# A change to a kernel

A Trainium2 kernel in raw Bass. Each change is traced through the code before it is run; then its result is given, and at the end why.

## The inputs

From the reference program:

~~~python
kernel_name = 'mk_hybrid_d1_jaxref_r8_1d3fa1'
~~~

The reference program's inputs, by name, type and shape:

~~~text
L0_attn_a_x: float32 [4, 256, 256]
L0_attn_a_Wq: float32 [256, 256]
L0_attn_a_bq: float32 [256]
L0_attn_a_Wk: float32 [256, 256]
L0_attn_a_bk: float32 [256]
L0_attn_a_Wv: float32 [256, 256]
L0_attn_a_bv: float32 [256]
L0_attn_a_Wo: float32 [256, 256]
L0_attn_a_bo: float32 [256]
L0_attn_b_w_qkvz: float32 [8192, 256]
L0_attn_b_w_ba: float32 [64, 256]
L0_attn_b_conv_w: float32 [6144, 1, 4]
L0_attn_b_A_log: float32 [32]
L0_attn_b_dt_bias: float32 [32]
L0_attn_b_norm_weight: float32 [64]
L0_attn_b_w_out: float32 [256, 2048]
L0_ffn_gate_w: float32 [16, 256]
L0_ffn_w_gate: float32 [16, 256, 176]
L0_ffn_w_up: float32 [16, 256, 176]
L0_ffn_w_down: float32 [16, 176, 256]
L0_ffn_ws_gate: float32 [256, 352]
L0_ffn_ws_up: float32 [256, 352]
L0_ffn_ws_down: float32 [352, 256]
~~~

## The kernel

This version passes the check below. Parts that the changes do not touch are left out, as marked.

~~~python
import numpy as np
import concourse.bass as bass
from concourse import mybir
from contextlib import ExitStack, contextmanager
F32 = mybir.dt.float32
BF16 = mybir.dt.bfloat16
U32 = mybir.dt.uint32
ALU = mybir.AluOpType
ACT = mybir.ActivationFunctionType
AX = mybir.AxisListType
P = 128
B, T, H = 4, 256, 256
# ... lines 13 to 18 left out
E, I, CAP = 16, 176, 128
# ... lines 20 to 24 left out
TAPS = 4
# ... lines 26 to 29 left out
def bc(ap, axis, n):
    v = ap.unsqueeze(axis)
    return v.to_broadcast([n if a == axis else s for a, s in enumerate(v.shape)])
# ... lines 33 to 42 left out
def stage_load(k, I_):
    nc = k.nc
    with semaphores(nc) as take, nc.Block() as block:
        loaded = take("common_loaded")
        @block.sync
        def _(sp):
            xs = I_["x"].rearrange("b (h p) d -> p (b h) d", p=P)
            sp.dma_start(k.X[:, :, :], xs).then_inc(loaded, 16)
# ... lines 51 to 58 left out
def stage_attention_a(k, I_):
    nc, X, ident, PS = k.nc, k.X, k.ident, k.PS
    NS = NHA
    with semaphores(nc) as take, ExitStack() as ctx:
        def sb(name, shape, dt=F32):
            return ctx.enter_context(nc.sbuf_tensor(name, shape, dt))
        def sem(name):
            return take(name)
# ... lines 67 to 126 left out
        with nc.Block() as block:
# ... lines 128 to 246 left out
            def _(dve):
# ... lines 248 to 269 left out
                for n in range(NT):
                    nc.vector.bn_stats(stats[:, n, :], X[:, n, :]).then_inc(stats_done, 1)
# ... lines 272 to 277 left out
                with dve.Fori(0, B) as i:
                    for n in range(2):
                        t = bass.ds(2 * i + n, 1)
                        nc.vector.tensor_scalar(xn[:, n, :], X[:, t, :], mv[:, t, 0], rstd[:, t],
                                                ALU.subtract, ALU.mult).then_inc(xn_done, 1)
# ... lines 283 to 287 left out
                    for n in range(2):
                        for u in range(2):
                            c0 = 2 * H + u * P
                            dst = v_pad[:, n, u, :].rearrange("p (r c) -> p r c", c=VPITCH)[:, :, 0:HSA]
                            nc.vector.tensor_tensor(
                                dst, PS[:, 2, n * H + u * P:n * H + (u + 1) * P].rearrange("p (r c) -> p r c", c=HSA),
                                b_qkv[:, c0:c0 + P].rearrange("p (r c) -> p r c", c=HSA), ALU.add).then_inc(qk_done, 1)
                    dve.wait_ge(qk_done, i * 6 + 2)
                    for n in range(2):
                        heads = qk[:, n, :].rearrange("p (a h c) -> p a h c", a=2, c=HSA)
                        for a in range(2):
                            nc.vector.tensor_tensor(
                                qk_cos[:, n, a * H:(a + 1) * H].rearrange("p (h c) -> p h c", c=HSA),
                                heads[:, a], bc(cos[:, n, a, :], 1, NHA), ALU.mult).then_inc(rope_parts, 1)
                            for e in range(2):
                                out = qk_sin[:, n, a * H:(a + 1) * H].rearrange("p (h e c) -> p h e c", e=2, c=8)
                                nc.vector.tensor_tensor(
                                    out[:, :, e, :], heads[:, a, :, (1 - e) * 8:(2 - e) * 8],
                                    bc(sin[:, n, a, e * 8:(e + 1) * 8], 1, NHA), ALU.mult).then_inc(rope_parts, 1)
# ... lines 307 to 311 left out
                    for u in range(2):
                        nc.vector.tensor_tensor(
                            kT[:, u, :, :], bc(TR[1][:, u].rearrange("p n t -> p (n t)"), 1, HPT),
                            bc(head_rows[:, :], 2, T), ALU.mult).then_inc(kT_done, 1)
# ... lines 316 to 323 left out
                    nc.vector.tensor_tensor(y[:, :, :], YB, bc(b_o[:, :], 1, 2), ALU.add).then_inc(y_done, 1)
                    dve.wait_ge(y_done, i + 1)
                    xs = X[:, bass.ds(2 * i, 2), :]
                    nc.vector.tensor_tensor(xs, xs, y[:, :, :], ALU.add).then_inc(x_done, 1)
                    dve.wait_ge(x_done, i + 1)
def stage_moe(k, I_, run, bufs, outs):
    nc, X, ident, PS = k.nc, k.X, k.ident, k.PS
    EG = 4
    with semaphores(nc) as take, ExitStack() as ctx:
        def sb(name, shape, dt=F32):
            return ctx.enter_context(nc.sbuf_tensor(f"m{run}_{name}", shape, dt))
        def sem(name):
            return take(f"m{run}_{name}")
# ... lines 337 to 362 left out
        with ExitStack() as c1:
# ... lines 364 to 405 left out
            with nc.Block() as block:
# ... lines 407 to 453 left out
                def _(dve):
                    for n in range(NT):
                        nc.vector.bn_stats(stats[:, n, :], X[:, n, :]).then_inc(stats_done, 1)
# ... lines 457 to 462 left out
                    for n in range(NT):
                        nc.vector.tensor_scalar(xn[:, n, :], X[:, n, :], mv[:, n, 0:1], rstd[:, n:n + 1],
                                                ALU.subtract, ALU.mult).then_inc(xn_done, 1)
                    nc.vector.tensor_copy(strict[:, :], k.tri_strict[:, :]).then_inc(const_ready, 1)
                    dve.wait_ge(logits_done, 1)
                    nc.vector.tensor_reduce(neg_max[:, :], LG, AX.X, ALU.max, negate=True).then_inc(step, 1)
                    dve.wait_ge(step, 1)
                    nc.vector.tensor_tensor(shifted[:, :, :], LG, bc(neg_max[:, :], 2, E), ALU.add).then_inc(step, 1)
                    dve.wait_ge(exp_done, 1)
                    nc.vector.tensor_reduce(total[:, :], ex[:, :, :], AX.X, ALU.add).then_inc(step, 1)
# ... lines 473 to 475 left out
                    nc.vector.tensor_tensor(scores[:, :, :], ex[:, :, :], bc(inv[:, :], 2, E), ALU.mult).then_inc(step, 1)
# ... lines 477 to 494 left out
                    for q in range(2):
                        nc.vector.tensor_tensor(rank_of[:, q], RK, chosen[:, q], ALU.mult).then_inc(step, 1)
                    dve.wait_ge(step, 26)
                    nc.vector.tensor_reduce(rank[:, :, :], rank_of[:, :, :, :], AX.X, ALU.add).then_inc(step, 1)
                    dve.wait_ge(step, 27)
                    nc.vector.tensor_scalar(over[:, :, :], rank[:, :, :], float(CAP), float(2 * E * CAP),
                                            ALU.is_ge, ALU.mult).then_inc(step, 1)
# ... lines 502 to 504 left out
                    nc.vector.tensor_tensor(far[:, :, :], rank[:, :, :], over[:, :, :], ALU.add).then_inc(step, 1)
# ... lines 506 to 521 left out
        with ExitStack() as c2:
# ... lines 523 to 555 left out
            with nc.Block() as block:
# ... lines 557 to 654 left out
                def _(dve):
                    with dve.Fori(0, NT * P // TH) as h:
                        for q, (c0, m) in enumerate(SHC):
                            dve.wait_ge(s_silu_done, h * NCH + q + 1)
                            nc.vector.tensor_tensor(s_h[0:m, q, :], s_gate[0:m, q % 2, :], UP[q % 2][1][0:m, :],
                                                    ALU.mult).then_inc(s_h_done, 1)
                        for n in range(2):
                            dve.wait_ge(s_y_done, h * 2 + n + 1)
                            xs = X[:, bass.ds(h * 4 + 2 * n, 2), :]
                            nc.vector.tensor_tensor(xs, xs, PS[:, 4 + n, :].rearrange("p (n d) -> p n d", n=2),
                                                    ALU.add).then_inc(s_x_done, 1)
# ... lines 666 to 675 left out
        with ExitStack() as c3:
# ... lines 677 to 680 left out
            def second(dve, n):
                dve.wait_ge(first_added, n + 1)
                nc.vector.scalar_tensor_tensor(out=X[:, n, :], in0=got[:, n, 1, :], scalar=top_w[:, n, 1:2],
                                               in1=X[:, n, :], op0=ALU.mult, op1=ALU.add)\
                    .then_inc(second_added, 1)
            with nc.Block() as block:
# ... lines 687 to 697 left out
                def _(dve):
                    for n in range(NT):
                        dve.wait_ge(gathered[n], 32)
                        nc.vector.scalar_tensor_tensor(out=X[:, n, :], in0=got[:, n, 0, :], scalar=top_w[:, n, 0:1],
                                                       in1=X[:, n, :], op0=ALU.mult, op1=ALU.add)\
# ... lines 703 to 707 left out
NG = 4
WPAIR = KC * 4 * P + 3 * TAPS
def stage_delta(k, I_):
    nc, X, ident, PS = k.nc, k.X, k.ident, k.PS
    NL = len(LEVELS)
    with semaphores(nc) as take, ExitStack() as ctx:
        def sb(name, shape, dt=F32):
            return ctx.enter_context(nc.sbuf_tensor("d_" + name, shape, dt))
        def sem(name):
            return take("d_" + name)
        xT = sb("xT", [P, KC, B * T])
# ... lines 719 to 721 left out
        pair_mask = sb("pair_mask", [P, P])
        after = sb("after", [P, P])
# ... lines 724 to 738 left out
        with ExitStack() as c1:
# ... lines 740 to 771 left out
            with nc.Block() as block:
                @block.sync
                def _(sp):
# ... lines 775 to 779 left out
                    sp.dma_start(pair_mask[:, :], I_["pair_mask"]).then_inc(setup_loaded, 16)
# ... lines 781 to 836 left out
                def _(dve):
                    for n in range(NT):
                        nc.vector.bn_stats(stats[:, n, :], X[:, n, :]).then_inc(stats_done, 1)
# ... lines 840 to 845 left out
                    for n in range(NT):
                        nc.vector.tensor_scalar(xn[:, n, :], X[:, n, :], mv[:, n, 0:1], rstd[:, n:n + 1],
                                                ALU.subtract, ALU.mult).then_inc(xn_done, 1)
                    dve.wait_ge(setup_loaded, 7 * 16)
                    nc.vector.tensor_scalar(gate_w[:, :], norm_w[:, :], 0.5, None, ALU.mult).then_inc(gate_dve, 1)
                    dve.wait_ge(gate_act, 2)
                    nc.vector.tensor_tensor(s_in[:, :, :], BA[:, :, NH:2 * NH], bc(dt_bias[:, :], 1, NT), ALU.add)\
                        .then_inc(gate_dve, 1)
                    nc.vector.tensor_scalar(beta[:, :, :].rearrange("p h n -> p n h"), half_tanh[:, :, :], 0.5, 0.5,
                                            ALU.mult, ALU.add).then_inc(gate_dve, 1)
                    dve.wait_ge(gate_act, 5)
                    dve.wait_ge(gate_dve, 3)
                    nc.vector.scalar_tensor_tensor(out=soft[:, :, :], in0=s_in[:, :, :], scalar=0.0,
                                                   in1=s_ln[:, :, :], op0=ALU.max, op1=ALU.add).then_inc(gate_dve, 1)
                    dve.wait_ge(gate_dve, 4)
                    nc.vector.scalar_tensor_tensor(out=g[:, :, :].rearrange("p h n -> p n h"), in0=soft[:, :, :],
                                                   scalar=-1.0, in1=bc(exp_a[:, :], 1, NT), op0=ALU.mult,
                                                   op1=ALU.mult).then_inc(gate_dve, 1)
        pad = sb("pad", [P, 3, B, PADT])
        conv = sb("conv", [P, 3, B, T])
# ... lines 866 to 872 left out
        k_rest = sb("k_rest", [P, 2, B, P])
        v_tok = sb("v_tok", [P, 2, NT, P])
        qkT = sb("qkT", [P, 2, NT, 2, P])
        g_tri = sb("g_tri", [P, NG, B, P])
        decay = sb("decay", [P, NG, B, P])
        decay_incl = sb("decay_incl", [P, NG, B, P])
        LT = sb("LT", [P, NG, B, P])
        AT = sb("AT", [P, NG, B, P])
        TT = sb("TT", [P, NG, B, P])
        TN = sb("TN", [P, NG, B, P])
        joined = sb("joined", [P, NG, B, P])
        rows_of = sb("rows_of", [P, NG, B, D])
        u = sb("u", [P, NG, B, D])
        state = sb("state", [P, B, D])
        seen = sb("seen", [P, 2, B, 2, D])
        resid = sb("resid", [P, 2, B, D])
        o_tok = sb("o_tok", [P, NT, P])
        o_square = sb("o_square", [P, NT, P])
        o_sum = sb("o_sum", [P, 2 * NT])
# ... lines 892 to 894 left out
        oT = sb("oT", [P, B * T])
        pads_zero = sem("pads_zero")
        proj_done = sem("proj_done")
        pad_done = sem("pad_done")
        z_in_psum = sem("z_in_psum")
        z_tanh_done = sem("z_tanh_done")
        w_gated_done = sem("w_gated_done")
        conv_step = [sem(f"conv_step{j}") for j in range(3)]
# ... lines 903 to 913 left out
        decay_in_psum = sem("decay_in_psum")
        decay_done = sem("decay_done")
        masked_done = sem("masked_done")
# ... lines 917 to 922 stand in the diff
        TN_done = sem("TN_done")
        join_in_psum = sem("join_in_psum")
        joined_done = sem("joined_done")
# ... lines 926 to 938 left out
        o_tok_done = sem("o_tok_done")
        o_square_done = sem("o_square_done")
        o_sum_done = sem("o_sum_done")
# ... lines 942 to 953 left out
        with nc.Block() as block:
            @block.sync
            def _(sp):
                def load_pair(p, slot):
                    sp.dma_start(w_pair[:, slot, :].unsqueeze(1), w_src(p)).then_inc(w_loaded[slot], 16)
                load_pair(0, 0)
                load_pair(1, 1)
                sp.dma_start(w_out[:, :].unsqueeze(1), wo_src(0)).then_inc(wo_loaded, 16)
# ... lines 962 to 970 stand in the diff
                sp.wait_ge(w_gated_done, NP - 1)
                sp.dma_start(w_out[:, :].unsqueeze(1), wo_src(NP - 1)).then_inc(wo_loaded, 16)
            @block.tensor
            def _(pe):
                def pairs_to(n):
                    return min(n, NP) if isinstance(n, int) else n
                def project(p, par, m):
# ... lines 978 to 982 left out
                    else:
                        pe.wait_ge(pad_done, p * 6 + m - 3)
# ... lines 985 to 990 left out
                def after_qkT(p, m):
                    if not (isinstance(p, int) and p == 0):
                        pe.wait_ge(qkT_done, (p - 1) * 4 + [3, 4, 1, 2][m])
                def project_z(p, par, m):
                    for n in range(4 * m, 4 * m + 4):
# ... lines 996 to 1002 stand in the diff
                    last.then_inc(z_in_psum, 1)
                def to_tokens(p, m):
                    j, half = m // 2, m % 2
# ... lines 1006 to 1012 stand in the diff
                            pe.wait_ge(x_done, (p - 2) * 4 + m + 1)
                    else:
# ... lines 1015 to 1028 left out
                def decays(p, q):
                    pe.wait_ge(g_tri_done, p * NG + q + 1)
                    if q == 0:
                        pe.wait_ge(pad_done, pairs_to(p + 2) * 6)
                        pe.wait_ge(z_tanh_done, p * 2 + 2)
                    pe.matmul(PS[:, q, :], after[:, :], g_tri[:, q, :, :].rearrange("p b t -> p (b t)"),
                              start=True, stop=True).then_inc(decay_in_psum, 1)
                def products_of(p, par, m):
# ... lines 1037 to 1046 left out
                        rows = qkT[hd * D:(hd + 1) * D, par, n, :, :]
                        last = pe.matmul(PS[:, m % 4, e * 2 * P:(e + 1) * 2 * P], rows[:, 0, :],
                                         rows.rearrange("p a t -> p (a t)"), start=True, stop=True)
# ... lines 1050 to 1077 stand in the diff
                                else:
                                    to_channels(p + 1, q - 2)
                        for q in range(NG):
                            pe.wait_ge(joined_done, (p * NL + lv) * NG + q + 1)
                            for b in range(B):
# ... lines 1083 to 1088 stand in the diff
                            for q in range(NG):
                                turn(p, lv + 1, q)
                def solve_first(q, right):
                    for b in range(B):
                        to = slice(0, P) if b == 0 else LOW
                        last = pe.matmul(G[q][to, b, LOW], TT[LOW, q, b, to], right(b)[LOW], start=True, stop=True)
                    last.then_inc(first_in_psum, 1)
                def carry(p, q, nth):
                    pe.wait_ge(first_done, p * NG + nth + 1)
                    for b in range(B):
                        to = slice(0, P) if b == 0 else HIGH
                        last = pe.matmul(G[q][to, b, HIGH], LT[LOW, q, b, to], rows_of[LOW, q, b, :],
                                         start=True, stop=True)
                    last.then_inc(carry_in_psum, 1)
                def solve_last(p, q, nth):
                    pe.wait_ge(less_done, p * NG + nth + 1)
                    for b in range(B):
                        of = slice(0, P) if b == 0 else HIGH
                        last = pe.matmul(G[q][HIGH, b, LOW], TT[of, q, b, HIGH], rows_of[of, q, b, :],
                                         start=True, stop=True)
                    last.then_inc(u_in_psum, 1)
                def out_rows(q):
                    for b in range(B):
                        last = pe.matmul(G[q][:, b, 0:D], AT[:, q, b, :], u[:, q, b, :], start=True, stop=True)
                    last.then_inc(o_in_psum, 1)
                def recur(p, par, ahead2, ahead):
# ... lines 1115 to 1121 left out
                    if ahead:
# ... lines 1123 to 1131 left out
                    for hd in range(2):
# ... lines 1133 to 1135 left out
                        for b in range(B):
# ... lines 1137 to 1142 left out
                    for hd in range(2):
                        q = 2 * hd + 1
                        pe.wait_ge(state_done, p * 2 + hd + 1)
                        for b in range(B):
# ... lines 1147 to 1161 left out
                    if ahead:
                        for m in range(2):
                            project_z(p + 1, 1 - par, m)
# ... lines 1165 to 1169 left out
                def turn_out(p, m):
                    if m == 0:
                        pe.wait_ge(AT_done, pairs_to(p + 2) * 2 * NG)
                    pe.wait_ge(o_out_done, p * 2 + m + 1)
                    for n in range(4 * m, 4 * m + 4):
                        last = pe.transpose(PS[:, m, n % 4 * P:(n % 4 + 1) * P], o_out[:, n, :], ident[:, :])
                    last.then_inc(oT_in_psum, 1)
                def project_out(p, m):
                    if m == 0:
                        pe.wait_ge(w_gated_done, p + 1)
                        pe.wait_ge(oT_done, p * 2 + 2)
                    for n in (2 * m, 2 * m + 1):
                        last = pe.matmul(PS[:, m, n % 2 * H:(n % 2 + 1) * H], oT[:, n * P:(n + 1) * P],
                                         w_gated[:, :], start=True, stop=True)
                    last.then_inc(y_in_psum, 1)
                def products(p, par):
                    for m in range(2 * NG):
                        products_of(p, par, m)
                def pair(p, par, ahead2=True, ahead=True, behind=True):
                    invert(p, par, ahead, behind)
                    recur(p, par, ahead2, ahead)
                    if ahead:
# ... lines 1192 to 1205 stand in the diff
                pair(0, 0, behind=False)
                with pe.Fori(0, NP // 2 - 2) as i:
                    pair(2 * i + 1, 1)
# ... lines 1209 to 1211 left out
                pair(NP - 1, 1, ahead2=False, ahead=False)
                for m in range(2):
                    turn_out(NP - 1, m)
                for m in range(4):
                    project_out(NP - 1, m)
            @block.scalar
            def _(act):
                def copy_projected(p, m):
                    j, half = m // 2, m % 2
                    if m % 2 == 0 and not (isinstance(p, int) and p == 0):
                        act.wait_ge(conv_step[j], p * TAPS)
                    act.wait_ge(proj_done, p * 6 + m + 1)
                    nc.scalar.copy(pad[:, j, 2 * half:2 * half + 2, TAPS - 1:PADT],
                                   PS[:, m % 4, :].rearrange("p (b t) -> p b t", b=2)).then_inc(pad_done, 1)
                def tanh_z(p, par, m):
                    act.wait_ge(z_in_psum, p * 2 + m + 1)
                    nc.scalar.activation(z_tanh[:, par, 4 * m:4 * m + 4, :], four(2 + m), ACT.Tanh, scale=0.5)\
                        .then_inc(z_tanh_done, 1)
                def square_of(p, m):
                    act.wait_ge(tok_in_psum, p * 6 + m + 1)
                    if not (isinstance(p, int) and p == 0 and m < 2):
# ... lines 1233 to 1242 left out
                def first_tap(p, par, j):
                    w0 = KC * 4 * P + j * TAPS + TAPS - 1
                    if not (isinstance(p, int) and p == 0):
                        act.wait_ge(tok_in_psum, (p - 1) * 6 + 2 * j + 2)
                    act.wait_ge(pad_done, p * 6 + 2 * j + 2)
                    nc.scalar.activation(conv[:, j], pad[:, j, :, TAPS - 1:TAPS - 1 + T], ACT.Copy,
                                         scale=w_pair[:, par, w0:w0 + 1]).then_inc(conv_step[j], 1)
# ... lines 1250 to 1252 left out
                def invert(p, par, ahead, behind):
                    for lv in range(NL):
                        for q in range(NG):
                            act.wait_ge(TN_in_psum, (p * NL + lv) * NG + q + 1)
# ... lines 1257 to 1263 stand in the diff
                                square_of(p + 1, 2 * (lv - 2) + m)
                        if ahead and lv == 4:
                            for m in range(2):
# ... lines 1267 to 1272 left out
                def recur(p, par, ahead2, ahead):
# ... lines 1274 to 1278 left out
                    if ahead:
# ... lines 1280 to 1295 left out
                    if ahead:
                        for m in range(2):
                            tanh_z(p + 1, 1 - par, m)
                        for q in range(NG):
                            exp_decay(p + 1, q)
                    act.wait_ge(o_tok_done, p * NG + NG)
                    nc.scalar.activation(o_square[:, :, :], o_tok[:, :, :], ACT.Square,
                                         scale=float(D) ** -0.5).then_inc(o_square_done, 1)
# ... lines 1304 to 1307 left out
                def pair(p, par, ahead2=True, ahead=True, behind=True):
                    invert(p, par, ahead, behind)
                    recur(p, par, ahead2, ahead)
                act.wait_ge(pads_zero, 1)
                for m in range(6):
# ... lines 1313 to 1320 stand in the diff
                    copy_v(0, 0, m)
                for m in range(4):
# ... lines 1323 to 1328 stand in the diff
                with act.Fori(0, NP // 2 - 2) as i:
                    pair(2 * i + 1, 1)
                    pair(2 * i + 2, 0)
                pair(NP - 3, 1)
                pair(NP - 2, 0, ahead2=False)
                pair(NP - 1, 1, ahead2=False, ahead=False)
                copy_oT(NP - 1)
            @block.vector
            def _(dve):
                def conv_tap(p, par, j, step):
                    tap = TAPS - 1 - step
                    w0 = KC * 4 * P + j * TAPS + tap
                    dve.wait_ge(conv_step[j], p * TAPS + step)
                    nc.vector.scalar_tensor_tensor(
                        out=conv[:, j], in0=pad[:, j, :, tap:tap + T], scalar=w_pair[:, par, w0:w0 + 1],
                        in1=conv[:, j], op0=ALU.mult, op1=ALU.add).then_inc(conv_step[j], 1)
                def lengths(p, m):
                    dve.wait_ge(square_done, p * 4 + m + 1)
                    nc.vector.tensor_reduce(ssum[:, m, :], square[:, m % 2].rearrange("p n (h d) -> p (n h) d", h=2),
                                            AX.X, ALU.add).then_inc(ssum_done, 1)
                def unit(p, m):
                    dve.wait_ge(rnorm_done, p * 4 + m + 1)
                    nc.vector.tensor_tensor(
                        qk_tok[:, m // 2, 4 * (m % 2):4 * (m % 2) + 4, :].rearrange("p n (h d) -> p (n h) d", h=2),
                        PS[:, m, :].rearrange("p (a d) -> p a d", d=D), bc(rnorm[:, m, :], 2, D),
                        ALU.mult).then_inc(qk_tok_done, 1)
                def weigh_products(p, m):
                    q, pairb = m // 2, m % 2
                    hd, ch = q // 2, q % 2
                    dve.wait_ge(kk_in_psum, p * 2 * NG + m + 1)
                    dve.wait_ge(masked_done, p * NG + q + 1)
                    prod = PS[:, m % 4, :].rearrange("p (e a t) -> p e a t", e=2, a=2)
                    for e in range(2):
                        b = 2 * pairb + e
                        bt = beta[:, bass.ds(2 * p + hd, 1), 2 * b + ch]
                        nc.vector.scalar_tensor_tensor(out=LT[:, q, b, :], in0=prod[:, e, 0, :], scalar=bt,
                                                       in1=decay[:, q, b, :], op0=ALU.mult,
                                                       op1=ALU.mult).then_inc(LT_done, 1)
# ... lines 1367 to 1398 stand in the diff
                    dve.wait_ge(carry_in_psum, p * NG + nth + 1)
                    nc.vector.tensor_tensor(rows_of[HIGH, q], right, G[q][HIGH, :, HIGH], ALU.subtract)\
                        .then_inc(less_done, 1)
                def scale_u(p, hd, ch):
                    dve.wait_ge(u_in_psum, p * NG + 2 * ch + hd + 1)
                    nc.vector.tensor_tensor(u[:, 2 * hd + ch], G[2 * hd + ch][:, :, 0:D], by_head(beta, p, hd, ch),
                                            ALU.mult).then_inc(u_done, 1)
                def recur(p, par):
# ... lines 1407 to 1411 left out
                    for hd in range(2):
                        dve.wait_ge(o_in_psum, p * NG + hd + 1)
                        nc.vector.tensor_copy(o_tok[:, 0:NT:2, heads[hd]], G[2 * hd][:, :, 0:D])\
                            .then_inc(o_tok_done, 1)
                    for hd in range(2):
                        dve.wait_ge(seen_in_psum, p * 2 + hd + 1)
                        dec = bc(grow[:, bass.ds(2 * p + hd, 1), 1:NT:2].rearrange("p o n -> p (o n)"), 2, 2 * D)
                        nc.vector.tensor_tensor(seen[:, hd].rearrange("p b a d -> p b (a d)"), G[2 * hd + 1],
                                                dec, ALU.mult).then_inc(seen_done, 1)
# ... lines 1421 to 1425 left out
                    for hd in range(2):
                        scale_u(p, hd, 1)
                    for hd in range(2):
# ... lines 1429 to 1438 stand in the diff
                        nc.vector.scalar_tensor_tensor(out=o_out[:, 4 * m:4 * m + 4, :],
                                                       in0=z_tanh[:, par, 4 * m:4 * m + 4, :], scalar=1.0,
                                                       in1=o_out[:, 4 * m:4 * m + 4, :], op0=ALU.add,
                                                       op1=ALU.mult).then_inc(o_out_done, 1)
                def add_out(p, m):
                    dve.wait_ge(y_in_psum, p * 4 + m + 1)
                    xs = X[:, 2 * m:2 * m + 2, :]
                    nc.vector.tensor_tensor(xs, xs, PS[:, m, :].rearrange("p (n d) -> p n d", n=2), ALU.add)\
                        .then_inc(x_done, 1)
                def pair(p, par, ahead=True, behind=True):
# ... lines 1449 to 1458 stand in the diff
                    for step in range(1, TAPS):
                        conv_tap(0, 0, j, step)
# ... lines 1461 to 1468 stand in the diff
                    pair(2 * i + 2, 0)
                pair(NP - 3, 1)
                pair(NP - 2, 0)
                pair(NP - 1, 1, ahead=False)
                gate_out(NP - 1, 1)
                for m in range(4):
                    add_out(NP - 1, m)
            @block.gpsimd
            def _(pool):
                def make_g_tri(p, q):
                    hd, ch = q // 2, q % 2
                    if not (isinstance(p, int) and p == 0):
                        pool.wait_ge(decay_in_psum, (p - 1) * NG + q + 1)
                    col = g[:, bass.ds(2 * p + hd, 1), ch:NT:2].rearrange("p o n -> p (o n)")
                    pool.tensor_tensor(g_tri[:, q], bc(k.tri_incl[:, :], 1, B), bc(col, 2, P), ALU.mult)\
                        .then_inc(g_tri_done, 1)
                def inverse_lengths(p, m):
                    pool.wait_ge(ssum_done, p * 4 + m + 1)
                    pool.tensor_tensor(ssum_e[:, m, :], ssum[:, m, :], norm_eps[:, 8 * (m // 2):8 * (m // 2) + 8],
                                       ALU.add).then_inc(ssum_e_done, 1)
# ... lines 1489 to 1491 left out
                def decay_k(p, par):
                    pool.wait_ge(qk_tok_done, p * 4 + 4)
                    for hd in range(2):
                        col = rest[:, bass.ds(2 * p + hd, 1), 0:NT:2].rearrange("p o n -> p (o n)")
                        last = pool.tensor_tensor(k_rest[:, par, :, hd * D:(hd + 1) * D],
                                                  qk_tok[:, 1, 0:NT:2, hd * D:(hd + 1) * D], bc(col, 2, D), ALU.mult)
                    last.then_inc(k_rest_done, 1)
                def mask_decay(p, q):
                    pool.wait_ge(decay_done, p * NG + q + 1)
# ... lines 1501 to 1510 stand in the diff
                    for q in range(NG):
                        mask_decay(p, q)
                def norm_out(p):
                    pool.wait_ge(o_sum_done, p + 1)
                    pool.tensor_tensor(o_sum_e[:, :], o_sum[:, :], o_eps[:, :], ALU.add)\
# ... lines 1516 to 1520 left out
                    pool.tensor_tensor(o_out[:, :, :].rearrange("p n (h d) -> p (n h) d", h=2),
                                       o_tok[:, :, :].rearrange("p n (h d) -> p (n h) d", h=2),
                                       bc(o_rnorm[:, :], 2, D), ALU.mult).then_inc(o_unit_done, 1)
                def pair(p, par, ahead=True):
                    if ahead:
# ... lines 1526 to 1549 left out
                pair(NP - 1, 1, ahead=False)
def build(nc, I_, out):
# ... lines 1552 to 1555 left out
    with ExitStack() as ctx:
        def sb(name, shape):
            return ctx.enter_context(nc.sbuf_tensor(name, shape, F32))
        k.X = sb("residual", [P, NT, H])
# ... lines 1560 to 1563 left out
        k.PS = ctx.enter_context(nc.psum_tensor("psum", [P, 8, 512], F32))
# ... lines 1565 to 1569 left out
        with semaphores(nc) as take, nc.Block() as block:
            stored = take("stored_out")
            @block.sync
            def _(sp):
                sp.dma_start(out.rearrange("b (h p) d -> p (b h) d", p=P), k.X[:, :, :]).then_inc(stored, 16)
                sp.wait_ge(stored, 16)
def host_constants():
# ... lines 1577 to 1598 left out
    out["pair_mask"] = ((j % 2 == 1) & (i == j - 1)).astype(f)
    return out
def lay_out(x):
# ... lines 1602 to 1627 left out
    taps = g[d + "conv_w"].reshape(3, NP, P, TAPS).transpose(1, 2, 0, 3).reshape(NP, P, 3 * TAPS)
# ... lines 1629 to 1638 left out
def kernel(**inputs):
# ... lines 1640 to 1645 left out
    out = nc.dram_tensor("out_x", [B, T, H], F32, kind="ExternalOutput").ap()
# ... lines 1647 to 1649 left out
~~~

## The check

Each version is built for the chip and then run in the instruction-level simulator with its race detector on. The run must end, and the outputs must be finite and agree with the reference within bounds. A version can fail by a data race, a semaphore race, a deadlock, NaN or inf, wrong values, a read of memory that it has not written, or a refusal by the build. The simulator fills memory that was never written with NaN and refuses most reads of bytes that still belong to an earlier tile.

## Change 1, to the kernel above

~~~diff
--- before.py
+++ after.py
@@ -917,6 +917,7 @@
         kk_in_psum = sem("kk_in_psum")
         LT_done = sem("LT_done")
         AT_done = sem("AT_done")
+        picked_done = sem("picked_done")
         pairs_done = sem("pairs_done")
         TT_done = sem("TT_done")
         TN_in_psum = sem("TN_in_psum")
@@ -962,9 +963,8 @@
                 with sp.Fori(1, NP // 2) as i:
                     for par in range(2):
                         p = sp.snap(2 * i + par)
-                        z_count, conv_count, before = sp.snap((p - 1) * 2), sp.snap((p - 1) * TAPS), sp.snap(p - 1)
+                        z_count, before = sp.snap((p - 1) * 2), sp.snap(p - 1)
                         sp.wait_ge(z_in_psum, z_count)
-                        sp.wait_ge(conv_step[2], conv_count)
                         load_pair(p, par)
                         sp.wait_ge(w_gated_done, before)
                         sp.dma_start(w_out[:, :].unsqueeze(1), wo_src(before)).then_inc(wo_loaded, 16)
@@ -996,7 +996,7 @@
                         for c in range(KC):
                             w0 = (c * 4 + 3) * P
                             if n == 4 * m and c == 0:
-                                pe.wait_ge(pad_done, 6 if isinstance(p, int) and p == 0 else pairs_to(p + 2) * 6)
+                                pe.wait_ge(pad_done, pairs_to(p + 2) * 6)
                             last = pe.matmul(PS[:, 2 + m, n % 4 * P:(n % 4 + 1) * P],
                                              xT[:, c, n * P:(n + 1) * P], w_pair[:, par, w0:w0 + P],
                                              start=(c == 0), stop=(c == KC - 1))
@@ -1006,7 +1006,7 @@
                     pe.wait_ge(conv_step[j], (p + 1) * TAPS)
                     if m < 4:
                         if isinstance(p, int) and p == 0:
-                            pe.wait_ge(z_tanh_done, 2)
+                            pe.wait_ge(pad_done, 6)
                         elif isinstance(p, int) and p == 1:
                             pe.wait_ge(AT_done, 2 * NG)
                         else:
@@ -1050,28 +1050,27 @@
                     last.then_inc(kk_in_psum, 1)
                 def turn(p, lv, q):
                     if lv == 0:
-                        pe.wait_ge(pairs_done, p * 2 * NG + 2 * q + 2)
+                        pe.wait_ge(pairs_done, p * NG + q + 1)
                     else:
                         pe.wait_ge(TT_done, (p * NL + lv - 1) * NG + q + 1)
                     for b in range(B):
                         last = pe.transpose(G[q][:, b, :], TT[:, q, b, :], ident[:, :])
                     last.then_inc(TN_in_psum, 1)
                 def invert(p, par, ahead, behind):
-                    for q in range(NG):
-                        if behind:
-                            pe.wait_ge(o_tok_done, p * NG)
-                        turn(p, 0, q)
+                    if behind:
+                        pe.wait_ge(o_tok_done, p * NG)
+                    turn(p, 0, 0)
                     for lv in range(NL):
                         for q in range(NG):
+                            if lv == 0 and q < NG - 1:
+                                turn(p, 0, q + 1)
                             pe.wait_ge(TN_done, (p * NL + lv) * NG + q + 1)
                             for b in range(B):
                                 last = pe.matmul(G[q][:, b, :], LT[:, q, b, :], TN[:, q, b, :],
                                                  start=True, stop=True)
                             last.then_inc(join_in_psum, 1)
-                            if behind and lv == 0 and q >= 2:
-                                turn_out(p - 1, q - 2)
-                            if behind and lv == 1:
-                                project_out(p - 1, q)
+                            if behind and lv == 1 and q in (1, 3):
+                                turn_out(p - 1, q // 2)
                             if ahead and lv == 4:
                                 if q < 2:
                                     to_tokens(p + 1, 4 + q)
@@ -1083,6 +1082,8 @@
                                 last = pe.matmul(G[q][:, b, :], joined[:, q, b, :], TT[:, q, b, :],
                                                  start=True, stop=True)
                             last.then_inc(delta_in_psum, 1)
+                            if behind and lv == 1:
+                                project_out(p - 1, q)
                             if ahead and lv == 2:
                                 to_tokens(p + 1, q)
                         if lv < NL - 1:
@@ -1192,14 +1193,14 @@
                         products(p + 1, 1 - par)
                 for m in range(6):
                     project(0, 0, m)
-                for m in range(2):
-                    project_z(0, 0, m)
                 for m in range(6):
                     to_tokens(0, m)
                 for m in range(4):
                     to_channels(0, m)
                 for m in range(6):
                     project(1, 1, m)
+                for m in range(2):
+                    project_z(0, 0, m)
                 for q in range(NG):
                     decays(0, q)
                 products(0, 0)
@@ -1257,7 +1258,7 @@
                             nc.scalar.copy(TN[:, q], G[q]).then_inc(TN_done, 1)
                             if ahead and lv in (0, 1, 2) and q == 1:
                                 first_tap(p + 1, 1 - par, lv)
-                        if behind and lv == 0:
+                        if behind and lv == 1:
                             copy_oT(p - 1)
                         if ahead and lv in (2, 3):
                             for m in range(2):
@@ -1313,8 +1314,6 @@
                     copy_projected(0, m)
                 for j in range(3):
                     first_tap(0, 0, j)
-                for m in range(2):
-                    tanh_z(0, 0, m)
                 for m in range(4):
                     square_of(0, m)
                 for m in range(2):
@@ -1323,6 +1322,8 @@
                     copy_qkT(0, 0, m)
                 for m in range(6):
                     copy_projected(1, m)
+                for m in range(2):
+                    tanh_z(0, 0, m)
                 for q in range(NG):
                     exp_decay(0, q)
                 pair(0, 0, behind=False)
@@ -1367,32 +1368,43 @@
                     nc.vector.tensor_tensor(AT[:, q, 2 * pairb:2 * pairb + 2, :], prod[:, :, 1, :],
                                             decay_incl[:, q, 2 * pairb:2 * pairb + 2, :], ALU.mult)\
                         .then_inc(AT_done, 1)
+                def pick_pairs(p, q):
+                    dve.wait_ge(LT_done, (p * NG + q) * B + B)
+                    nc.vector.tensor_tensor(TT[:, q], LT[:, q], bc(pair_mask[:, :], 1, B), ALU.mult)\
+                        .then_inc(picked_done, 1)
+                def sum_out(p):
+                    dve.wait_ge(o_square_done, p + 1)
+                    nc.vector.tensor_reduce(o_sum[:, :], o_square[:, :, :].rearrange("p n (h d) -> p (n h) d", h=2),
+                                            AX.X, ALU.add).then_inc(o_sum_done, 1)
+                def products(p):
+                    for q in range(NG):
+                        weigh_products(p, 2 * q)
+                        weigh_products(p, 2 * q + 1)
+                        pick_pairs(p, q)
+                        if q == 1 and not (isinstance(p, int) and p == 0):
+                            sum_out(p - 1)
                 def invert(p, par, ahead, behind):
                     for lv in range(NL):
                         for q in range(NG):
                             dve.wait_ge(join_in_psum, (p * NL + lv) * NG + q + 1)
                             nc.vector.tensor_tensor(joined[:, q], G[q], bc(off_mask[:, lv, :], 1, B), ALU.mult)\
                                 .then_inc(joined_done, 1)
-                            if ahead and lv < 2 and q > 0:
-                                conv_tap(p + 1, 1 - par, lv, q)
-                            if ahead and lv == 2 and q == 3:
-                                conv_tap(p + 1, 1 - par, 2, 1)
-                            if ahead and lv == 3 and q in (1, 3):
-                                conv_tap(p + 1, 1 - par, 2, 2 + q // 2)
-                            if behind and lv == 0 and q == 1:
-                                gate_out(p - 1, 1 - par)
+                            if ahead and lv in (0, 1, 3) and q > 0:
+                                conv_tap(p + 1, 1 - par, min(lv, 2), q)
+                            if behind and lv == 2:
+                                add_out(p - 1, q)
+                            if ahead and lv == 3 and q in (0, 2):
+                                unit(p + 1, q // 2)
+                            if ahead and lv == 4 and q < 2:
+                                unit(p + 1, 2 + q)
                         for q in range(NG):
                             dve.wait_ge(delta_in_psum, (p * NL + lv) * NG + q + 1)
                             nc.vector.tensor_tensor(TT[:, q], TT[:, q], G[q], ALU.subtract).then_inc(TT_done, 1)
-                            if behind and lv == 1 and q >= 2:
-                                add_out(p - 1, q - 2)
-                            if behind and lv == 2 and q == 0:
-                                add_out(p - 1, 2)
-                                add_out(p - 1, 3)
-                            if ahead and lv in (2, 3) and q < 2:
-                                lengths(p + 1, 2 * (lv - 2) + q)
-                            if ahead and lv in (2, 3) and q >= 2:
-                                unit(p + 1, 2 * (lv - 2) + q - 2)
+                        if behind and lv == 0:
+                            gate_out(p - 1, 1 - par)
+                        if ahead and lv in (2, 3):
+                            for m in range(2):
+                                lengths(p + 1, 2 * (lv - 2) + m)
                 def by_head(t, p, hd, ch):
                     return bc(t[:, bass.ds(2 * p + hd, 1), ch:NT:2].rearrange("p o n -> p (o n)"), 2, D)
                 def less_carry(p, q, nth, right):
@@ -1429,10 +1441,6 @@
                         dve.wait_ge(o_in_psum, p * NG + 2 + hd + 1)
                         nc.vector.tensor_tensor(o_tok[:, 1:NT:2, heads[hd]], G[2 * hd + 1][:, :, 0:D],
                                                 seen[:, hd, :, 1, :], ALU.add).then_inc(o_tok_done, 1)
-                def sum_out(p):
-                    dve.wait_ge(o_square_done, p + 1)
-                    nc.vector.tensor_reduce(o_sum[:, :], o_square[:, :, :].rearrange("p n (h d) -> p (n h) d", h=2),
-                                            AX.X, ALU.add).then_inc(o_sum_done, 1)
                 def gate_out(p, par):
                     dve.wait_ge(o_unit_done, p + 1)
                     for m in range(2):
@@ -1449,10 +1457,7 @@
                     invert(p, par, ahead, behind)
                     recur(p, par)
                     if ahead:
-                        for m in range(2 * NG):
-                            weigh_products(p + 1, m)
-                            if m == 3:
-                                sum_out(p)
+                        products(p + 1)
                     else:
                         sum_out(p)
                 for j in range(3):
@@ -1461,8 +1466,7 @@
                 for m in range(4):
                     lengths(0, m)
                     unit(0, m)
-                for m in range(2 * NG):
-                    weigh_products(0, m)
+                products(0)
                 pair(0, 0, behind=False)
                 with dve.Fori(0, NP // 2 - 2) as i:
                     pair(2 * i + 1, 1)
@@ -1501,10 +1505,7 @@
                     pool.tensor_tensor(decay_incl[:, q], decay[:, q], bc(k.tri_incl[:, :], 1, B), ALU.mult)\
                         .then_inc(masked_done, 1)
                 def invert_pairs(p, q):
-                    pool.wait_ge(LT_done, (p * NG + q) * B + B)
-                    pool.tensor_tensor(TT[:, q], LT[:, q], bc(pair_mask[:, :], 1, B), ALU.mult)\
-                        .then_inc(pairs_done, 1)
-                    pool.wait_ge(pairs_done, p * 2 * NG + 2 * q + 1)
+                    pool.wait_ge(picked_done, p * NG + q + 1)
                     pool.tensor_tensor(TT[:, q], bc(ident[:, :], 1, B), TT[:, q], ALU.subtract)\
                         .then_inc(pairs_done, 1)
                 def ready_decays(p):
~~~

### Trace

1. Hunks in order:
   - New semaphore `picked_done`.
   - SP loses `wait_ge(conv_step[2], conv_count)` before `load_pair(p, par)` (buffer `w_pair`).
   - `project_z(0)` now waits for `pad_done` 12 (banks 2 and 3).
   - `to_tokens(0, m<4)` waits for `pad_done` 6 instead of `z_tanh_done` 2 (banks 0 to 3).
   - `turn` level 0 waits for `p * NG + q + 1` of `pairs_done`; the `o_tok_done` wait is hoisted and the turns are interleaved with the first matmuls.
   - `turn_out` moves to level 1, q 1 and 3; `project_out` moves to the second loop of level 1.
   - The prologue puts `project_z(0)` after `project(1)`; ACT moves `tanh_z(0)` to match and `copy_oT` to level 1.
   - DVE gains `pick_pairs` (TT, LT, `pair_mask`) and `products`; conv taps, `unit`, `lengths`, `add_out`, `gate_out` and `sum_out` move.
   - Pool's `invert_pairs` keeps only the subtraction.

2. SP's removed wait. `load_pair(p, par)` overwrites the slot of pair p-2, whose tap columns ACT reads in `first_tap` and DVE in `conv_tap`. Does `z_in_psum >= (p-1)*2` cover those reads? For p=2 it asks for 2, which is both halves of `project_z(0)`. In the new prologue PE first runs `to_tokens(0, 0..5)`, each with `pe.wait_ge(conv_step[j], (p + 1) * TAPS)`, so all of j=0,1,2 have reached 4. For p=3, `project_z(1)` stands in `recur(0)`, after `to_tokens(1, 4..5)` at level 4 waited for `conv_step[2]` 8 and level 2 waited for j=0,1. The same holds for every later p. Under the old prologue `project_z(0)` preceded those waits, which is why the removal and the move belong together. The order is now carried through PE.

3. Prologue banks. `project(0, m)` fills `PS[:, m%4]`; the six copies raise `pad_done` to 6. `to_tokens(0, m<4)` with `pad_done >= 6` therefore follows every ACT read of banks 0 to 3. No z data is there any more, so `z_tanh_done` is not needed. Only ACT increments `pad_done`, in order.
   `project_z(0)` writes banks 2 and 3, last holding `project(1, 2..3)`. `pairs_to(2) * 6` = 12 follows all of ACT's copies of pair 1. `decays(0, 0)` waits for `pad_done` 12 and `z_tanh_done` 2 before overwriting banks 0 to 3.
   ACT's order is copies of pair 1, `tanh_z(0)`, `exp_decay(0)`; PE's is `project(1)`, `project_z(0)`, `decays(0)`. Neither waits for a later item of the other.

4. `pick_pairs` counts. Two calls of `weigh_products` with two heads' worth of `e` give four `LT_done` per q. For p=0, q=0 the wait is 4; for p=1, q=3 it is (4+3)*4+4 = 32. Those are exactly the increments DVE has just issued, so the wait can be met and makes the same-engine read of LT safe; the Trainium skill's VectorE page says the drain alone would not.
   `picked_done` gets one per q, and Pool waits for `p * NG + q + 1`. `pairs_done` gets one per q, and `turn` waits for the same number. No other printed wait on `pairs_done` keeps the doubled count.

5. Does DVE's early write of `TT[:, q]` overtake PE's reads from the previous pair? The last reads are in `solve_last`, followed by `u_in_psum`. DVE runs `scale_u` for both hd and both ch in `recur(p)`, and the last wait there is `p * NG + 4`. `products(p + 1)` comes after `recur(p)` on DVE, so all four solves have completed. Pool's in-place subtraction of pair p comes before PE's turn, which comes before what DVE already waited for. Closed.
   `pair_mask` is loaded on `setup_loaded` in the earlier block, and DVE itself waited there for `7 * 16`; the operands are all SBUF fp32 `[P, B, P]` starting at partition 0.

6. `invert` on PE. With `behind`, `o_tok_done >= p * NG` once covers all four G. At level 0: turn q=0, then turn q=1, wait for `TN_done` of q=0, matmul q=0, and so on to q=3. `turn` increments `TN_in_psum` in q order, which is ACT's order, and each matmul over `G[q]` waits for ACT's copy of it. ACT needs nothing but `TN_in_psum` there.

7. The output path, pair p=1.
   - DVE runs `gate_out(0, ·)` after all level 0 subtractions; it waits for `o_unit_done` 1 from Pool, whose `norm_out(0)` needs `sum_out(0)`, issued in `products(1)`.
   - PE reaches `turn_out(0, 0)` at level 1, q=1: waits for `AT_done` 16 and `o_out_done` 1, both from DVE work that needs only PE's level 0.
   - ACT copies the four level 1 TN, then `copy_oT(0)`.
   - PE's second loop emits delta q=0, then `project_out(0, 0)` waits for `oT_done` 2, which ACT can give. Banks 0 and 1 are free by `oT_done`, banks 2 and 3 by `AT_done`.
   - DVE's `add_out(0, q)` is in level 2's first loop; `y_in_psum` 1 to 4 come from level 1.
   - PE's `to_tokens(2, q)` in level 2's second loop waits for `x_done` q+1. All four are issued in DVE's first loop, which needs only `join_in_psum` of level 2. No cycle.

8. `z_tanh` slot `1 - par`: `gate_out(p-1)` reads it, `tanh_z(p+1)` overwrites it. PE's `turn_out` waited for `o_out_done` before `project_z(p+1)`, whose `z_in_psum` ACT waits for. Ordered. `o_tok` is rewritten in `recur(p)` after DVE's `o_unit_done` wait in `gate_out`.

9. Conv and normalisation. Level 3 with `min(lv, 2)` gives j=2, steps 1, 2, 3 at q=1, 2, 3; `first_tap(p+1, 2)` is ACT's at level 2. All j=2 taps precede PE's level 4 `to_tokens(p+1, 4)`. `lengths` 0 and 1 end level 2, where ACT's squares follow PE's `to_tokens`; `TT_done` of the level is already issued, so PE is not held. `unit` 0 and 1 run at level 3, `unit` 2 and 3 at level 4, q=0 and 1.

10. Can the late `unit` close a cycle? PE's level 4 q=0 runs `to_tokens(p+1, 4)`, q=1 runs `to_tokens(p+1, 5)`, q=2 and 3 run `to_channels`. DVE reaches `unit` 3 after `join_in_psum` of q=1. A wait in `to_tokens(·, 4)` for all four of `qk_tok_done` would stop PE before q=1; that wait is left out (1015 to 1028). The printed banks do not require it: `after_qkT`'s `[3, 4, 1, 2]` puts `to_channels` 0 and 1 in banks 2 and 3, which suggests v in banks 0 and 1, freed by `unit` 0 and 1 of level 3. `to_channels` at q=2 may need all four units, and both level 4 units depend only on joins already issued. Nothing printed fails.

11. `sum_out(p - 1)` inside `products(p)`: for p=1 it waits for `o_square_done` 1; p=0 is skipped as an integer, and the last pair calls it directly. One call per pair. The Pool order in `pair` is left out, but no pick waits for Pool beyond `masked_done`, as `weigh_products` already did.

12. Forecast: no fault is met in the printed lines. The riskiest new access is DVE's write of `TT[:, q]` in `pick_pairs`, closed by `dve.wait_ge(u_in_psum, p * NG + 2 * ch + hd + 1)` in `scale_u`. The removed SP wait is closed by `conv_step` on PE before `project_z`. The remaining doubt is the unseen wait of `to_tokens(·, 4)` in step 10. The version should pass.

Verdict before the run: it passes the check (chance of passing: 86 in 100).

### Result

The version passed the check.

## Why change 1 passed

A near version failed with a data race:

~~~text
RaceCondition: Single-core race (core 0)
WRITE(d_w_pair) without proper synchronization with prior op READ(d_w_pair) which is Activation instruction #256, but this WRITE is only synchronized with Activation instructions through #255. The current op is SDMA packets on HWDGE queue of SP (qSPDynamicHW) engines 0,1,2,3,4,5,6,7,8,9,10,11,12,13,14,15 (#92 on engine 0).
Prior Instruction I-5684 : ACT Activation wait:S[d_pad_done]>=2 out=[dt.float32@d_conv_set:[[3072, 128], [1, 1024]]] in=[dt.float32@d_pad_set+3:[[3108, 128], [259, 4], [1, 256]], 0, dt.float32@d_w_pair_set+1027:[[2072, 128], [1, 1]], 0] func=ActivationFunctionType.Copy  update:S[d_conv_step0]++1
[cut]
~~~

From that version to this one (the hunks that bear on the fault; 16 others are left out):

~~~diff
--- before.py
+++ after.py
@@ -1192,6 +1194,4 @@
                 for m in range(6):
                     project(0, 0, m)
-                for m in range(2):
-                    project_z(0, 0, m)
                 for m in range(6):
                     to_tokens(0, m)
@@ -1200,4 +1200,6 @@
                 for m in range(6):
                     project(1, 1, m)
+                for m in range(2):
+                    project_z(0, 0, m)
                 for q in range(NG):
                     decays(0, q)
~~~

The easiest place to break was SP's reload of `w_pair`, because the change deletes `sp.wait_ge(conv_step[2], conv_count)` and leaves only `sp.wait_ge(z_in_psum, z_count)` before `load_pair(p, par)`. That wait must now imply that pair p-2's taps have been read by ACT and DVE.

It does, because `project_z(0)` was moved behind `to_tokens(0, m)`, and `to_tokens` holds `pe.wait_ge(conv_step[j], (p + 1) * TAPS)` for every j. PE has therefore seen ACT's `first_tap` and DVE's three taps finish before it can raise `z_in_psum` to 2.

In the near version the SP wait is already gone: a wait for `conv_step[2]` would have synchronized the load with ACT's `first_tap(0, 0, 2)`, which comes after instruction #256, while the message says only through #255. None of the hunks printed touches SP. There `project_z(0, 0, m)` still stands before `to_tokens(0, m)`. Its `z_in_psum` can reach 2 with taps still unread. The message names an SP DMA writing `d_w_pair` against an ACT Copy that reads one column of it, waits `pad_done>=2` and updates `d_conv_step0`: `first_tap(0, 0, 0)`.

The deciding rule comes from the message: a write must be ordered after the earlier read of the same bytes. The code supplies that order through PE's waits.

On a chip. No chip run of this version is shown, and a pass in the simulator leaves that open.

The trace in hindsight. The forecast was right. Step 2 decided it: it found that `conv_step` reaches SP through PE and that "the removal and the move belong together", which is the near version's fault. Three steps carry false words, and none of them changes the conclusion. Step 4 says "two heads' worth of `e`", but `e` picks a batch item (`b = 2 * pairb + e`) and the head is `q // 2`; its count of four is right. Step 6 says "ACT needs nothing but `TN_in_psum` there", but with `ahead` ACT also runs `first_tap(p + 1, 1 - par, 0)` after q=1 of level 0, which waits for `tok_in_psum` and `pad_done`; the pass shows that this closes no cycle in the simulator. Step 10 says that the level 4 units "depend only on joins already issued", but `unit` also waits for `rnorm_done`. Step 7: "Pool's `norm_out(0)` needs `sum_out(0)`, issued in `products(1)`" is true. But "banks 2 and 3 by `AT_done`" leaves out that `project_out` itself waits only for `w_gated_done` and `oT_done`; the `AT_done` wait is in `turn_out`, earlier on PE, so the conclusion stands. Step 9: "`TT_done` of the level is already issued" is true. Steps 10 and 11 rested on left-out lines, and step 10 guessed at the banks of v; the pass settles both doubts for the simulator.

To carry over. When a DMA's wait on a buffer's readers is removed, check that the wait left behind still implies that those readers have finished (here because PE itself had waited for them before it raised `z_in_psum`), the prologue's first trip included.
